# A change to a kernel

A Trainium2 kernel in raw Bass. Each change is traced through the code before it is run; then its result is given, and at the end why.

## The inputs

From the reference program:

~~~python
kernel_name = 'mk_seq_postln_d2_jaxref_r8_2346e7'
~~~

The reference program's inputs, by name, type and shape:

~~~text
L0_attn_x: float32 [4, 512, 128]
L0_attn_A_log: float32 [1, 1, 64]
L0_attn_Dmat: float32 [64, 128]
L0_attn_W_in: float32 [256, 128]
L0_attn_b_in: float32 [256]
L0_attn_W_xp: float32 [64, 128]
L0_attn_b_xp: float32 [64]
L0_attn_W_out: float32 [128, 128]
L0_attn_b_out: float32 [128]
L0_attn_gamma: float32 [128]
L0_attn_beta: float32 [128]
L0_ffn_gate_w: float32 [64, 128]
L0_ffn_gate_bias: float32 [64]
L0_ffn_Wg: float32 [64, 88, 128]
L0_ffn_Wu: float32 [64, 88, 128]
L0_ffn_Wd: float32 [64, 128, 88]
L0_ffn_Sg: float32 [176, 128]
L0_ffn_Su: float32 [176, 128]
L0_ffn_Sd: float32 [128, 176]
L1_attn_Wq: float32 [128, 128]
L1_attn_bq: float32 [128]
L1_attn_Wk: float32 [128, 128]
L1_attn_bk: float32 [128]
L1_attn_Wv: float32 [128, 128]
L1_attn_bv: float32 [128]
L1_attn_Wo: float32 [128, 128]
L1_attn_bo: float32 [128]
L1_ffn_k0: bool [256, 512]
L1_ffn_k1: bool [512, 512]
L1_ffn_k2: bool [512, 128]
L1_ffn_s0: float32 []
L1_ffn_s1: float32 []
L1_ffn_s2: float32 []
~~~

## The kernel

This version passes the check below. Parts that the changes do not touch are left out, as marked.

~~~python
from contextlib import ExitStack
import concourse.bass as bass
from concourse import mybir
P = 128
ALU = mybir.AluOpType
ACT = mybir.ActivationFunctionType
F32 = mybir.dt.float32
BF16 = mybir.dt.bfloat16
U8 = mybir.dt.uint8
U32 = mybir.dt.uint32
I32 = mybir.dt.int32
AX_X = mybir.AxisListType.X
EPS = 1e-5
ROUTED_SCALE = 2.5
HEADS = 16
# ... lines 16 to 22 stand in the diff
    T = B * L
    NT = T // P
    TB = L // P
    S = dmat.shape[0]
    E = gate_w.shape[1]
    EG = E // GROUPS
    I2 = w_gu.shape[2]
    I = I2 // 2
    KI = 96
    TILES = (NT // 2, NT // 2)
    FIRST = (0, TILES[0])
    BODY = 16
    BLOCKS = [-(-(n * P * TOP_K + E * (P - 1)) // (P * BODY)) * BODY for n in TILES]
    BODIES = [n // BODY for n in BLOCKS]
    NB = sum(BLOCKS)
    MINGLED = NT - BODIES[0] - 2
    NPAIR = NB // 2
# ... lines 40 to 44 left out
    AHEAD_ROWS = (TOP_K, TOP_K)
    HD = M // HEADS
    HG = 4
    GB = HEADS // HG
    NGR = B * GB
    SCALE = float(M) ** -0.5
# ... lines 51 to 60 left out
    MINE = TILES[0] - 2
# ... lines 62 to 74 left out
    PLACE = {chunk: n for n, chunk in enumerate(CHUNKS)}
# ... lines 76 to 90 left out
    with ExitStack() as ctx:
        def sb(name, shape, dt=F32):
            return ctx.enter_context(nc.sbuf_tensor(name, shape, dt))
        def sem(name):
            return ctx.enter_context(nc.semaphore(name))
# ... lines 96 to 106 left out
        rstd = sb("rstd", [P, NT])
        minus_half = sb("minus_half", [P, TB])
        idf = sb("idf", [P, P])
        idb = sb("idb", [P, P], BF16)
        marks = sb("marks", [P, 2], BF16)
        w_in_s = sb("w_in_s", [P, 2 * M])
        w_xp_s = sb("w_xp_s", [P, S])
        dmat_s = sb("dmat_s", [P, M])
        w_out_s = sb("w_out_s", [P, M])
        gamma_s, beta_s = sb("gamma_s", [P, 1]), sb("beta_s", [P, 1])
        b_in_s = sb("b_in_s", [P, 2])
        b_xp_s, decay = sb("b_xp_s", [P, 1]), sb("decay", [P, 1])
        b_qk_s = sb("b_qk_s", [P, 2])
        rows = sb("rows", [P, 3, M])
        bias_row = sb("bias_row", [P, E])
        gate_s = sb("gate_s", [P, E])
        sc = sb("sc", [P, NT, E])
# ... lines 124 to 143 stand in the diff
        tab = sb("tab", [1, AHEAD + NB], I32)
        dst = sb("dst", [P, NT, TOP_K])
        idx = sb("idx", [P, NT, TOP_K], U32)
        wk = sb("wk", [P, NT, TOP_K])
        wsum = sb("wsum", [P, TOP_K])
        picked = g1[:].rearrange("p t g a -> p (t g a)").rearrange("p (k e) -> p k e", e=E)
        sg = sb("sg", [P, 2, 2, I])
        hm = sb("hm", [P, 2, 2, KI])
        hmT = sb("hmT", [P, 2, 2, P])
        xbT = sb("xbT", [P, 2, 2, P])
        wsh_s = sb("wsh_s", [P, 2 * I2])
        wshd_s = sb("wshd_s", [P, 2, M])
        w_qkv_s = sb("w_qkv_s", [P, 3 * M])
        w_o_s = sb("w_o_s", [P, M])
        kb = sb("kb", [P, 2, F], U8)
        kb1 = sb("kb1", [P, FC, F], U8)
        kb2 = sb("kb2", [P, FC, M], U8)
# ... lines 161 to 167 left out
        spare = slice(half, half + 3 * TOP_K * M)
# ... lines 169 to 172 left out
        gb = big[:, 2:4].rearrange("p a (s k m) -> p (a s) k m", k=TOP_K, m=M)
        gb2 = arena[:, spare].rearrange("p (s k m) -> p s k m", k=TOP_K, m=M)
        late_slot = big[:, 1, T - TOP_K * M:T].rearrange("p (k m) -> p k m", m=M)
# ... lines 176 to 184 left out
        assert FC * L == T and 2 * hidden_parts + T <= half and 2 * hidden_parts <= E * M and hidden_parts <= 2 * T
        xp = arena[:, 0:hidden_parts].bitcast(BF16).rearrange("p (c n) -> p c n", c=NP)
        pair = big[:, 2:4].rearrange("p a n -> p (a n)")
        h1, h2 = ([a.bitcast(BF16).rearrange("p (c k n) -> p c k n", c=NP, k=FC) for a in two] for two in
                  ((arena[:, hidden_parts:2 * hidden_parts], arena[:, E * I2:E * I2 + hidden_parts]),
                   (arena[:, E * I2 + hidden_parts:E * I2 + 2 * hidden_parts], pair[:, 0:hidden_parts])))
        hid, rest = (a.rearrange("p (c n) -> p c n", c=FC) for a in (big[:, 0], arena[:, 2 * hidden_parts:2 * hidden_parts + T]))
        qf, qr, oT = (t[:].rearrange("p t e -> p (t e)").rearrange("p (o n) -> p o n", o=2) for t in (sc, ra, ch))
        parts = places[:].rearrange("p a n -> p (a n)").rearrange("p (o c n) -> p o c n", o=2, c=NP)
        vs = keep[:].rearrange("p t e -> p (t e)").rearrange("p (k m h c) -> p k m h c", k=2, m=TB, h=HG)
        mx = sb("mx", [P, 2, HG * TB])
        mr = sb("mr", [P, 2, HG * TB])
        mp = sb("mp", [P, 2, P // (HG * TB), HG * TB], BF16)
        zeros = sb("zeros", [P, 4 * M])
        mT = sb("mT", [NP * HG * TB, 2, P], BF16)
        rc = sb("rc", [P, TB, HG])
        untouched = -(-HG * L // (2 * min(I2, M)))
# ... lines 202 to 210 stand in the diff
                return gb[:, t % 4]
            return late_slot if n % 4 == 3 else gb2[:, n % 4]
        ps = ctx.enter_context(nc.psum_tensor("ps", [P, 8, 512], F32))
        xd, od = ([nc.dram_tensor(f"{n}{f}", (BLOCKS[f] * P, M), F32, kind="Internal").ap() for f in range(2)] for n in ("xd", "od"))
        scr = [nc.dram_tensor(f"scr{o}", (B, PARTS[o], HD, HEADS, L), BF16, kind="Internal").ap() for o in range(2)]
        s_idf = sem("s_idf")
        s_x = [sem(f"s_x{q}") for q in range(B)]
        s_w, s_wx, s_wo, s_we, s_wa = sem("s_w"), sem("s_wx"), sem("s_wo"), sem("s_we"), sem("s_wa")
        s_one, s_below = sem("s_one"), sem("s_below")
        s_idb, s_const, s_decay = sem("s_idb"), sem("s_const"), sem("s_decay")
        s_st, s_rstd, s_v, s_p, s_xn = sem("s_st"), sem("s_rstd"), sem("s_v"), sem("s_p"), sem("s_xn")
        s_tr, s_trs = sem("s_tr"), sem("s_trs")
        s_xz, s_xzs, s_u, s_h = sem("s_xz"), sem("s_xzs"), sem("s_u"), sem("s_h")
# ... lines 224 to 230 stand in the diff
        rows_back, comb, summed, s_wk = sem("rows_back"), sem("comb"), sem("summed"), sem("s_wk")
        xt_ready, x_copied, s_sh = sem("xt_ready"), sem("x_copied"), sem("s_sh")
        gu_ready, sg_ready, hm_ready = sem("gu_ready"), sem("sg_ready"), sem("hm_ready")
        th_ready, th_copied, d_ready, acc_done = sem("th_ready"), sem("th_copied"), sem("d_ready"), sem("acc_done")
        s_qk, s_qks, s_part, s_split = sem("s_qk"), sem("s_qks"), sem("s_part"), sem("s_split")
        s_pw = [sem(f"s_pw{o}") for o in range(2)]
        s_stk = [sem(f"s_stk{r}") for r in range(2 * GB)]
        s_blank, s_vv, s_vvs = sem("s_blank"), sem("s_vv"), sem("s_vvs")
        stack_ready = sem("stack_ready")
        s1_ready, s1_free, split_done = sem("s1_ready"), sem("s1_free"), sem("split_done")
        mT_ready, mT_copied, max_in = sem("mT_ready"), sem("mT_copied"), sem("max_in")
        s2_ready, exp_ready, pv_done = sem("s2_ready"), sem("exp_ready"), sem("pv_done")
        vs_ready, o_evac, o_turn, o_norm = sem("vs_ready"), sem("o_evac"), sem("o_turn"), sem("o_norm")
        rc_done, s_vs = sem("rc_done"), sem("s_vs")
        s_pr, s_kf, s_f, s_fs, s_out, s_r = sem("s_pr"), sem("s_kf"), sem("s_f"), sem("s_fs"), sem("s_out"), sem("s_r")
        s_fo, s_hid, s_rest, s_mid, s_xp = sem("s_fo"), sem("s_hid"), sem("s_rest"), sem("s_mid"), sem("s_xp")
        block = ctx.enter_context(nc.Block())
# ... lines 248 to 269 left out
        def _(sp):
# ... lines 271 to 273 left out
            for dst, src in ((decay[0:S], a_log), (decay[S:2 * S], a_log), (gamma_s[:], gamma), (beta_s[:], beta),
                             (w_in_s[:], w_in), (b_in_s[:], b_in)):
                sp.dma_start(dst, src).then_inc(s_w, 16)
            for dst, src in ((w_xp_s[:], w_xp), (b_xp_s[0:S], b_xp), (b_xp_s[S:2 * S], b_xp), (dmat_s[0:S], dmat),
                             (dmat_s[S:2 * S], dmat)):
                sp.dma_start(dst, src).then_inc(s_wx, 16)
            for dst, src in ((w_out_s[:], w_out), (rows[:, 0], b_out.broadcast_to([P, M])),
                             (gate_s[:], gate_w), (bias_row[:], gate_bias.broadcast_to([P, E]))):
                sp.dma_start(dst, src).then_inc(s_wo, 16)
            def clear_rows(f):
                sp.dma_start(xd[f].rearrange("(p b c) m -> p b (c m)", p=P, c=4),
                             zeros[:].unsqueeze(1).broadcast_to([P, BLOCKS[f] // 4, 4 * M])).then_inc(s_zero[f], 16)
            sp.wait_ge(s_zeros, 1)
# ... lines 287 to 292 left out
            sp.dma_start(arena[I:KI, E * I2:E * (I2 + M)].rearrange("p (a n) -> p a n", n=4 * M),
                         zeros[I:KI].unsqueeze(1).broadcast_to([KI - I, E // 4, 4 * M])).then_inc(s_we, 16)
            clear_rows(1)
            for dst, src in ((rows[:, 1], b_v.broadcast_to([P, M])), (rows[:, 2], b_o.broadcast_to([P, M])),
                             (w_qkv_s[:], w_qkv), (w_o_s[:], w_o), (b_qk_s[:], b_qk), (s_row[:], s012.broadcast_to([P, 3])),
                             (kb[:], k0.rearrange("(a p) n -> p a n", p=P)), (kb1[:], k1.rearrange("(c p) n -> p c n", p=P)),
                             (kb2[:], k2.rearrange("(c p) n -> p c n", p=P))):
                sp.dma_start(dst, src).then_inc(s_wa, 16)
            for f in range(2):
                sp.wait_ge(s_eid, f + 1)
                for c in range(COLS[f]):
                    at, n = AHEAD + f * BLOCKS[0] + P * c, min(P, BLOCKS[f] - P * c)
                    sp.dma_start(tab[0:1, at:at + n], eid[0:n, f * COLS[0] + c:f * COLS[0] + c + 1]).then_inc(s_tab, 16)
            for r in range(AHEAD_ROWS[0]):
                sp.wait_ge(s_sc[0][r], 16 * (TILES[0] * TOP_K // AHEAD_ROWS[0]))
# ... lines 308 to 312 left out
            def quad_out(r, body, dst, at):
                sp.wait_ge(acc_done, body * 8 + (2 * r + 4))
                sp.dma_start(dst[:, bass.ds(at, 1)].rearrange("p a j m -> p (a j) m"), ob[:, r]).then_inc(stq[r], 16)
            def quads(body, src, at, dst, store):
                for r in range(4):
                    quad_in(r, body, src, at + r)
                    if r >= 2:
                        quad_out(r - 2, body, dst, store + (r - 2))
                    else:
                        quad_out(r + 2, body - 1, dst, store + (r - 2))
# ... lines 323 to 331 left out
            for r in range(AHEAD_ROWS[1]):
                sp.wait_ge(s_sc[1][r], 16 * (TILES[1] * TOP_K // AHEAD_ROWS[1]))
# ... lines 334 to 347 left out
            sp.wait_ge(d_ready, NT + (BLOCKS[0] + untouched * TILES[1]) // 2)
# ... lines 349 to 382 left out
        @block.gpsimd
        def _(pool):
            pn = [0]
            def own(ins):
                pn[0] += 1
                ins.then_inc(s_p, 1)
                pool.wait_ge(s_p, pn[0])
            def rstd_of(k):
                pool.wait_ge(s_st, k + 1)
                q = k % B
                r = rstd[:, TB * q:TB * q + TB]
                own(pool.tensor_scalar(r, mv[:, TB * q:TB * q + TB, 1], EPS, None, ALU.add))
                pool.tensor_tensor(r, r, minus_half[:], ALU.pow).then_inc(s_rstd, 1)
            own(pool.memset(minus_half[:], -0.5))
            own(pool.memset(zeros[:], 0.0))
            pool.sem_inc(s_zeros, 1)
# ... lines 399 to 421 stand in the diff
            own(pool.affine_select(out=marks[:], in_=marks[:], pattern=[[0, 2]], compare_op=ALU.is_ge, fill=0.0, base=-KM,
                                   channel_multiplier=1))
            pool.sem_inc(s_below, 1)
            for q in range(B, 2 * B):
# ... lines 426 to 434 stand in the diff
                        if n >= flying:
                            pool.wait_ge(s_sc[f][n % flying], 16 * (n // flying))
                        pool.indirect_dma_start(out=xd[f], out_offset=bass.IndirectOffsetOnAxis(ap=idx[:, t, k:k + 1], axis=0),
                                                in_=xt[:, t], in_offset=None).then_inc(s_sc[f][n % flying], 16)
            own(pool.memset(vs, 0.0))
            own(pool.memset(vs[:, :, :, :, HD:HD + 1], 1.0))
            pool.sem_inc(s_vs, 1)
            def bring(f, t, slot, first=0, last=TOP_K):
                for k in range(first, last):
                    if t >= 1:
                        pool.wait_ge(g_in[k], 16 * t)
                    pool.indirect_dma_start(out=slot[:, k], out_offset=None, in_=od[f],
                                            in_offset=bass.IndirectOffsetOnAxis(ap=idx[:, t, k:k + 1], axis=0)).then_inc(g_in[k], 16)
            def landed(t):
                for k in range(TOP_K):
                    pool.wait_ge(g_in[k], 16 * (t + 1))
            def sum_rows(t):
# ... lines 452 to 454 left out
                own(pool.tensor_tensor(slot, slot, wk[:, t].unsqueeze(2).broadcast_to([P, TOP_K, M]), ALU.mult))
                for n in (4, 2, 1):
                    own(pool.tensor_tensor(slot[:, 0:n], slot[:, 0:n], slot[:, n:2 * n], ALU.add))
                own(pool.tensor_tensor(tmp[:, t], slot[:, 0], xb[:, t], ALU.add))
# ... lines 459 to 462 left out
            for t in range(TILES[0]):
                if t >= 4:
                    pool.wait_ge(comb, TOP_K * (t - 3))
# ... lines 466 to 472 left out
                bring(0, t, gb[:, t % 4], 5, TOP_K)
# ... lines 474 to 478 left out
            bring(1, FIRST[1], back_slot(FIRST[1]))
            rstd_of(2 * B + 1)
            for t in range(FIRST[1] + 1, NT):
# ... lines 482 to 484 left out
                bring(1, t, back_slot(t), 2, TOP_K)
                sum_rows(t - 1)
            sum_rows(NT - 1)
            def qk_parts(b):
                for o in range(2):
                    pool.wait_ge(s_qks, 2 * b + o + 1)
                    own(pool.tensor_tensor(qr[:, o], qf[:, o], parts[:, o, 0], ALU.subtract))
                    own(pool.tensor_copy(parts[:, o, 1], qr[:, o]))
                    pool.tensor_tensor(parts[:, o, 2], qr[:, o], parts[:, o, 1], ALU.subtract).then_inc(s_part, 1)
# ... lines 494 to 498 left out
            own(pool.tensor_scalar(upper, kb[:, 0], 2.0, None, ALU.mult))
            own(pool.tensor_scalar(lower, kb[:, 1], 2.0, None, ALU.mult))
            own(pool.tensor_tensor(w0, upper, lower, ALU.subtract))
            own(pool.tensor_scalar(w1, kb1[:], 2.0, -1.0, ALU.mult, ALU.add))
            own(pool.tensor_scalar(w2, kb2[:], 2.0, -1.0, ALU.mult, ALU.add))
            pool.tensor_scalar(s_row[:, 0:2], s_row[:, 0:2], 2.0, None, ALU.mult).then_inc(s_kf, 1)
            pool.wait_ge(s_xn, 3 * B)
            pool.tensor_tensor(xb[:], xt[:], rows[:, 2:3].broadcast_to([P, NT, M]), ALU.add).then_inc(s_xb, 1)
            for q in range(3 * B, 4 * B - 1):
                rstd_of(q)
            for n, (b, layer, c) in enumerate(CHUNKS[:-1]):
# ... lines 510 to 515 left out
            for a, (lo, hi) in enumerate(ENDS):
# ... lines 517 to 520 left out
        def _(act):
# ... lines 522 to 527 left out
            def turned(k, dst, **how):
                act.wait_ge(s_tr, k + 1)
                act.activation(dst, ps[:, k % B, :], ACT.Identity, **how).then_inc(s_trs, 1)
            for b in range(B):
                turned(b, xT[:, L * b:L * b + L], scale=gamma_s[:], bias=beta_s[:])
            for o, (dst, f) in enumerate(((xpT, ACT.Silu), (zT, ACT.Sigmoid))):
                for b in range(B):
                    act.wait_ge(s_xz, B * o + b + 1)
                    act.activation(dst[:, b], ps[:, 4 + b, :], f, bias=b_in_s[:, o:o + 1]).then_inc(s_xzs, 1)
            for a in range(2):
# ... lines 538 to 540 left out
                act.activation(sc[:, NT // 2 * a:NT // 2 * (a + 1), :], ps[:, 4 + a, :].rearrange("p (t e) -> p t e", e=E),
# ... lines 542 to 549 left out
            def act_pair(s, u, earlier=0, beside=None):
# ... lines 551 to 558 left out
                if beside is not None:
                    beside(s)
# ... lines 561 to 585 left out
            def blank(i, o):
                top, at = ((P, 0), (KI, E * I2))[o]
                cols = HG * L // 2
                ins = act.activation(arena[64:top, at + cols * i:at + cols * i + cols], marks[64:top].bitcast(F32).broadcast_to([top - 64, cols]), ACT.Copy)
# ... lines 590 to 593 left out
            act.wait_ge(d_ready, NT + (BLOCKS[0] + untouched * TILES[1]) // 2)
            def beside(s):
                what, b = WITH_PAIRS.get(s, ("", 0))
                if what == "x":
                    turn_in(b, beside_pairs(s))
                elif what:
                    qk_in(b, "qk".index(what), beside_pairs(s))
            for s in range(EARLY, NPAIR + DN):
                act_pair(s, s % 8, 0, beside)
# ... lines 603 to 635 left out
            def hidden(n, cols=slice(0, L)):
                b, layer, c = CHUNKS[n]
                act.wait_ge(s_f, n + 1)
                act.activation((h1, h2)[layer][b % 2][:, 0, c, cols], ps[:, n % FC, cols], ACT.Relu, scale=s_row[:, layer:layer + 1])
                if n >= FC:
                    act.wait_ge(s_rest, n - FC + 1)
                act.activation(hid[:, n % FC, cols], ps[:, n % FC, cols], ACT.Relu, scale=s_row[:, layer:layer + 1]).then_inc(s_hid, 1)
            def act_group(i, k):
                for mt in range(1, TB):
                    if isinstance(i, int) and i == 0 and mt == 1:
                        act.wait_ge(summed, TILES[0] - MINE)
# ... lines 647 to 667 left out
            act.wait_ge(comb, TOP_K * MINE)
# ... lines 669 to 685 left out
            for lo, hi in ENDS:
                hidden(len(CHUNKS) - 1, slice(lo, hi))
        @block.vector
        def _(v):
            vn = [0]
            def own(ins):
                vn[0] += 1
                ins.then_inc(s_v, 1)
                v.wait_ge(s_v, vn[0])
# ... lines 695 to 701 left out
            def normalise(dst, src, k):
# ... lines 703 to 705 left out
                for t in range(TB * q, TB * q + TB):
                    ins = v.tensor_scalar(dst[:, t], src[:, t], mv[:, t, 0:1], rstd[:, t:t + 1], ALU.subtract, ALU.mult)
                ins.then_inc(s_xn, 1)
            v.memset(dst[0:1], 1.0).then_inc(s_one, 1)
            own(v.memset(cnt[:, 0:2], 0.0))
# ... lines 711 to 722 left out
            for j in range(B // 2):
                v.wait_ge(s_u, 2 * j + 2)
                own(v.tensor_scalar(uT[:, j], ps[:, j, :], b_xp_s[:], None, ALU.add))
                v.tensor_tensor_scan(hT[:, j], decay[:].broadcast_to([P, L]), uT[:, j], 0.0, ALU.mult, ALU.add).then_inc(s_h, 1)
            for b in range(B):
                v.wait_ge(s_y, b + 1)
                v.wait_ge(s_xzs, B + b + 1)
                v.tensor_tensor(ysT[:, :, b], ps[:, 4 + b, :], zT[:, b], ALU.mult).then_inc(s_ys, 1)
            def add_mixer(q):
                v.wait_ge(s_yo, q + 1)
                own(v.scalar_tensor_tensor(out=tmp[:, TB * q:TB * q + TB], in0=xt[:, TB * q:TB * q + TB], scalar=2.0,
                                           in1=ps[:, q].rearrange("p (t m) -> p t m", m=M), op0=ALU.mult, op1=ALU.add))
# ... lines 735 to 737 left out
            normalise(xt, tmp, B)
            normalise(xt, tmp, B + 1)
            add_mixer(2)
            add_mixer(3)
            v.wait_ge(s_const, 1)
            def shared(t):
                if t < NT:
                    v.wait_ge(sg_ready, t + 1)
                    v.tensor_tensor(hm[:, t % 2, :, 0:I], sg[:, t % 2], ps[:, 2 + t % 2, I2:2 * I2].rearrange("p (a i) -> p a i", a=2),
                                    ALU.mult).then_inc(hm_ready, 1)
                if t >= 2:
                    v.wait_ge(d_ready, t - 1)
                    v.tensor_tensor(xb[:, t - 2], ps[:, 6 + t % 2, 0:M], xt[:, t - 2], ALU.add).then_inc(s_sh, 1)
            def route(f):
                def beside(*steps):
                    if f == 1:
                        for t in steps:
# ... lines 755 to 761 stand in the diff
                c4 = fch.rearrange("p t (g a) -> p t g a", a=EG)
                m1, m2, m3, m4 = g1[:, ts], g2[:, ts], g3[:, ts], g4[:, ts]
                v.tensor_tensor(m1, c4[:, :, :, 0:4], c4[:, :, :, 4:8], ALU.max)
                own(v.tensor_tensor(m2, c4[:, :, :, 0:4], c4[:, :, :, 4:8], ALU.min))
                beside(0)
                r4, q4 = (a[:, :, 0:2 * GROUPS].rearrange("p t (g a) -> p t g a", a=2) for a in (fra, frb))
                v.tensor_tensor(m3, m1[:, :, :, 0:2], m1[:, :, :, 2:4], ALU.max)
                v.tensor_tensor(r4, m1[:, :, :, 0:2], m1[:, :, :, 2:4], ALU.min)
                own(v.tensor_tensor(q4, m2[:, :, :, 0:2], m2[:, :, :, 2:4], ALU.max))
                own(v.tensor_tensor(m4, r4, q4, ALU.max))
                beside(1)
                first, second, third = fra[:, :, 32:40], fra[:, :, 40:48], fra[:, :, 48:56]
                v.tensor_tensor(first, m3[:, :, :, 0], m3[:, :, :, 1], ALU.max)
                v.tensor_tensor(second, m3[:, :, :, 0], m3[:, :, :, 1], ALU.min)
                own(v.tensor_tensor(third, m4[:, :, :, 0], m4[:, :, :, 1], ALU.max))
# ... lines 777 to 856 stand in the diff
            own(v.tensor_scalar(cnt[:], cnt[:], ROUTED_SCALE, None, ALU.mult))
            own(v.tensor_tensor(rb[:], ra[:], cnt[:].unsqueeze(2).broadcast_to([P, NT, E]), ALU.mult))
            def weights_of(t, step):
                ts = bass.ds(t, 1)
                if step == 0:
                    v.tensor_tensor(picked, ch[:, ts].broadcast_to([P, TOP_K, E]),
                                    dst[:, ts].rearrange("p t k -> p (t k)").unsqueeze(2).broadcast_to([P, TOP_K, E]), ALU.is_equal).then_inc(s_wk, 1)
                    return
                v.wait_ge(s_wk, t * 4 + step)
                if step == 1:
                    v.tensor_tensor(picked, picked, rb[:, ts].broadcast_to([P, TOP_K, E]), ALU.mult).then_inc(s_wk, 1)
                elif step == 2:
                    v.tensor_reduce(wsum[:], picked, AX_X, ALU.add).then_inc(s_wk, 1)
                else:
                    v.tensor_copy(wk[:, ts].rearrange("p t k -> p (t k)"), wsum[:]).then_inc(s_wk, 1)
            def dve_pair(s, u):
                static = isinstance(s, int)
                if not static or GU <= s < NPAIR + GU:
                    v.wait_ge(sg_ready, s + (NT - GU + 1))
                    v.tensor_tensor(hm[:, (u - GU) % 2, :, 0:I], sg[:, (u - GU) % 2],
                                    ps[:, 2 + (u - GU) % 2, 0:2 * I2].rearrange("p (a i) -> p a i", a=2)[:, :, I:I2], ALU.mult).then_inc(hm_ready, 1)
# ... lines 878 to 880 left out
            def dve_body(t, s0, back=None):
                for u in range(8):
                    dve_pair(s0 + u, u)
                    if back is not None:
                        add_row(back, u)
                    if u % 2:
                        weights_of(t, u // 2)
            def add_row(t, k):
                if k >= 1:
                    v.wait_ge(comb, t * TOP_K + k)
                ts = bass.ds(t, 1)
                v.scalar_tensor_tensor(out=tmp[:, ts], in0=gb[:, bass.ds(t % 4, 1), k], scalar=wk[:, ts, k], in1=(tmp if k else xb)[:, ts],
                                       op0=ALU.mult, op1=ALU.add).then_inc(comb, 1)
# ... lines 894 to 898 left out
            def qk_part(b, o, step):
                if step == 0:
                    v.wait_ge(s_qks, 2 * b + o + 1)
                    v.tensor_tensor(qr[:, o], qf[:, o], parts[:, o, 0], ALU.subtract).then_inc(s_split, 1)
# ... lines 903 to 906 left out
                else:
                    v.tensor_tensor(parts[:, o, 2], qr[:, o], parts[:, o, 1], ALU.subtract).then_inc(s_part, 1)
# ... lines 909 to 912 left out
            for s in range(EARLY, NPAIR):
# ... lines 914 to 920 left out
                if s == EARLY:
                    v.wait_ge(comb, TOP_K * TB)
# ... lines 923 to 930 left out
            def v_in(b, bank):
                v.wait_ge(s_vv, b + 1)
                v.tensor_tensor(vt[:, GB * b:GB * b + GB].rearrange("p g m c -> p m g c"),
                                ps[:, bank].rearrange("p (m g c) -> p m g c", m=TB, g=GB),
                                rows[:, 1:2].rearrange("p a (g c) -> p a g c", g=GB).broadcast_to([P, TB, GB, HG * HD]),
                                ALU.add).then_inc(s_vvs, 1)
            def row_max(i, k, h, a):
                v.wait_ge(s1_ready, 2 * HG * i + (2 * h + a + 1))
                v.tensor_reduce(mx[:, k, TB * h + 2 * a:TB * h + 2 * a + 2], ps[:, 2 * a:2 * a + 2, :], AX_X,
# ... lines 940 to 945 left out
            def norm_out(i, k, step):
# ... lines 947 to 952 left out
                dst = otg[:, bass.ds(i // GB, 1), :, bass.ds(i % GB, 1), :].rearrange("p b m g (h c) -> p (b m) (g h) c", h=HG)
                v.tensor_tensor(dst, turnedv[:, :, :, 0:HD], rc[:].unsqueeze(3).broadcast_to([P, TB, HG, HD]),
                                ALU.mult).then_inc(o_norm, 1)
            def split_max(i, k, step):
                nm, r = mx[:, k], mr[:, k]
                if step == 0:
# ... lines 959 to 961 left out
                    v.scalar_tensor_tensor(out=mp[:, k, 0], in0=nm, scalar=-1.0, in1=zeros[:, 0:HG * TB], op0=ALU.mult, op1=ALU.add).then_inc(s_r, 1)
                elif step == 1:
                    v.wait_ge(s_r, 3 * i + 1)
                    v.scalar_tensor_tensor(out=r, in0=nm, scalar=-1.0, in1=mp[:, k, 0], op0=ALU.mult, op1=ALU.subtract).then_inc(s_r, 1)
# ... lines 966 to 968 left out
                else:
                    v.wait_ge(s_r, 3 * i + 3)
                    v.tensor_tensor(mp[:, k, 2], r, mp[:, k, 1], ALU.subtract).then_inc(split_done, 1)
            def dve_group(i, k):
                ahead = not isinstance(i, int) or i + 2 < NGR
                after = not isinstance(i, int) or i + 1 < NGR
                for h in range(HG):
                    for a in range(2):
# ... lines 977 to 980 left out
                        if isinstance(i, int):
# ... lines 982 to 985 left out
                            for b, i0 in ((1, 0), (2, 4)):
                                for n, place in enumerate(PARTS_AT):
# ... lines 988 to 1006 left out
            for h in range(HG):
                for a in range(2):
                    row_max(1, 1, h, a)
                    if h == 1 and a == 0:
                        v.wait_ge(summed, TILES[0] - MINE)
# ... lines 1012 to 1021 left out
            def add_x(q):
                v.wait_ge(s_pr, q + 1)
                own(v.tensor_tensor(tmp[:, TB * q:TB * q + TB], ps[:, q if q < B - 1 else 7].rearrange("p (t m) -> p t m", m=M),
                                    xb[:, TB * q:TB * q + TB], ALU.add))
                stats(tmp, q)
            def mlp_input(q):
                v.wait_ge(s_trs, INPUTS[q])
                cols = slice(L * q, L * q + L)
                own(v.tensor_tensor(qr[:, q % 2], xT[:, cols], xp[:, 0, cols], ALU.subtract))
                own(v.tensor_copy(xp[:, 1, cols], qr[:, q % 2]))
                v.tensor_tensor(xp[:, 2, cols], qr[:, q % 2], xp[:, 1, cols], ALU.subtract).then_inc(s_xp, 1)
            def last_part(n, a=0, cols=slice(0, L)):
# ... lines 1034 to 1036 left out
                v.tensor_tensor(h[:, 2, c, cols], rest[:, n % FC, cols], h[:, 1, c, cols], ALU.subtract).then_inc(s_fs, 1)
            def first_rest(n, a=0, cols=slice(0, L)):
# ... lines 1039 to 1042 left out
                v.tensor_tensor(rest[:, n % FC, cols], hid[:, n % FC, cols], (h1, h2)[layer][b % 2][:, 0, c, cols],
                                ALU.subtract).then_inc(s_rest, 1)
# ... lines 1045 to 1048 left out
            def add_mlp(q):
# ... lines 1050 to 1055 left out
                for a, src in enumerate(made):
                    cols = slice(TB * q + n * a, TB * q + n * a + n)
                    ins = v.scalar_tensor_tensor(out=tmp[:, cols], in0=src, scalar=s_row[:, 2:3], in1=xt[:, cols], op0=ALU.mult, op1=ALU.add)
# ... lines 1059 to 1102 left out
            first_rest(n, 0, slice(*ENDS[0]))
            first_rest(n, 1, slice(*ENDS[1]))
            last_part(n, 0, slice(*ENDS[0]))
            last_part(n, 1, slice(*ENDS[1]))
# ... lines 1107 to 1109 left out
        def _(pe):
# ... lines 1111 to 1139 left out
            for q in range(B):
                pe.matmul(ps[:, q, :], dst[0:1].rearrange("p t k -> p (t k)"), rows[0:1, 0:1].broadcast_to([1, TB, M]), start=True, stop=False)
# ... lines 1142 to 1148 left out
            def shared_expert():
                pe.wait_ge(s_we, 16 * 6)
                pe.wait_ge(s_lgs, 2)
                pe.wait_ge(s_idx, 1)
# ... lines 1153 to 1161 left out
                        pe.wait_ge(th_copied, t - 1)
                        if t >= 4:
                            pe.wait_ge(s_sh, t - 3)
                        for a in range(2):
                            ins = pe.matmul(ps[:, 6 + t % 2, 0:M], hmT[0:KI, t % 2, a], wshd_s[0:KI, a], start=(a == 0), stop=(a == 1))
                        ins.then_inc(d_ready, 1)
                pe.wait_ge(s_sh, NT)
            for f in range(2):
                for b in range(2 * f, 2 * f + 2):
                    pe.wait_ge(s_xn, B + b + 1)
                    turn(B + b, lambda t: xt[:, t])
                for t in range(HT):
                    if t % TB == 0:
                        pe.wait_ge(s_trs, B + 2 * f + t // TB + 1)
                    ins = pe.matmul(ps[:, 4 + f, E * t:E * t + E], xT[:, P * (HT * f + t):P * (HT * f + t) + P], gate_s[:],
                                    start=True, stop=True)
                ins.then_inc(s_lg, 1)
# ... lines 1179 to 1191 stand in the diff
                    pe.wait_ge(th_copied, s + (NT - DN + 1))
                    pe.wait_ge(acc_done, s - (DN - 1))
                    if copied is not None:
                        copied(s - 1)
                    for a in range(2):
                        ins = pe.matmul(ps[:, 6 + (u - DN) % 2, M * a:M * a + M], hmT[0:KI, (u - DN) % 2, a],
                                        wd_s[0:KI, bass.ds(expert(2 * (u - DN) + a), 1), :].rearrange("p a n -> p (a n)"), start=True, stop=True)
                    ins.then_inc(d_ready, 1)
                if beside is not None:
                    beside(s)
                if not static or TH <= s < NPAIR + TH:
                    pe.wait_ge(hm_ready, s + (NT - TH + 1))
                    for a in range(2):
                        ins = pe.transpose(ps[0:KI, 4 + (u - TH) % 2, P * a:P * a + P], hm[:, (u - TH) % 2, a], idf[:])
                    ins.then_inc(th_ready, 1)
                if not static or GU <= s < NPAIR + GU:
                    pe.wait_ge(x_copied, s - (GU - 1))
# ... lines 1209 to 1221 left out
            def pe_pairs(first, s0, pairs, beside=None, copied=None, last=None):
# ... lines 1223 to 1230 left out
                for u in range(pairs):
                    later = pairs == 8 and u in (1, 3, 5)
                    pe_pair(s0 + u, u, lambda b: ids[b], (lambda: load_ids(u // 2)) if later else None, beside, copied)
                    if last is not None:
                        last(s0 + u)
            pe.wait_ge(s_tab, 16 * sum(COLS))
            pe.wait_ge(s_idx, 2)
# ... lines 1238 to 1242 left out
            def turn_in(b, dst):
                pe.wait_ge(s_xn, 2 * B + b + 1)
                for t in range(TB):
                    ins = pe.transpose(dst[:, P * t:P * t + P], xt[:, TB * b + t], idf[:])
                ins.then_inc(s_tr, 1)
            def q_or_k(b, o, dst):
                pe.wait_ge(s_trs, 2 * B + b + 1)
                pe.wait_ge(s_qks, 2 * b + o)
                pe.matmul(dst, w_qkv_s[:, M * o:M * o + M], xT[:, L * b:L * b + L], start=True, stop=True).then_inc(s_qk, 1)
            def beside(s):
                what, b = WITH_PAIRS.get(s, ("", 0))
                if what:
                    pe.wait_ge(acc_done, s - (DN - 2))
                if what == "x":
                    turn_in(b, beside_pairs(s))
                elif what:
                    q_or_k(b, "qk".index(what), beside_pairs(s))
# ... lines 1260 to 1265 left out
            for body in range(EARLY // 8, EARLY // 8 + 2):
                pe_pairs(body * BODY, body * 8, 8, beside, beside_copied)
            def v_in(b, bank):
# ... lines 1269 to 1271 left out
                for t in range(TB):
                    ins = pe.matmul(ps[:, bank, P * t:P * t + P], xT[:, L * b + P * t:L * b + P * t + P], w_qkv_s[:, 2 * M:3 * M],
                                    start=True, stop=True)
                ins.then_inc(s_vv, 1)
            def head(i, h):
                if isinstance(i, int):
                    return slice(HG * (i % (2 * GB)) + h, HG * (i % (2 * GB)) + h + 1)
# ... lines 1279 to 1373 left out
            def out_in(b, dst):
                pe.wait_ge(o_norm, GB * (b + 1))
                for t in range(TB):
                    ins = pe.transpose(dst[:, P * t:P * t + P], ot[:, TB * b + t], idf[:])
                ins.then_inc(s_tr, 1)
            def project(b, dst):
                pe.wait_ge(s_trs, OUTS[b])
                for t in range(TB):
                    ins = pe.matmul(dst[:, P * t:P * t + P], xT[:, L * b + P * t:L * b + P * t + P], w_o_s[:], start=True, stop=True)
                ins.then_inc(s_pr, 1)
            def mlp_input(b, dst):
                pe.wait_ge(s_xn, 3 * B + b + 1)
                for t in range(TB):
                    ins = pe.transpose(dst[:, P * t:P * t + P], xt[:, TB * b + t], idf[:])
# ... lines 1388 to 1504 left out
~~~

## The check

Each version is built for the chip and then run in the instruction-level simulator with its race detector on. The run must end, and the outputs must be finite and agree with the reference within bounds. A version can fail by a data race, a semaphore race, a deadlock, NaN or inf, wrong values, a read of memory that it has not written, or a refusal by the build. The simulator fills memory that was never written with NaN and refuses most reads of bytes that still belong to an earlier tile. The race detector takes semaphore waits and drains, with what follows from them, as order. Queue order serves between TensorE's matmuls and transposes, except in the row-tile case below; on another engine it does not order a compute instruction's write after an earlier compute instruction's read, whatever the distance. It also counts as data races, when nothing orders them, two engines on one PSUM bank and 32-partition quadrant, reads included; two matmuls from different row tiles of one tiling mode into one bank and quadrant; and two Pool instructions in which different Q7 cores both read or both write the same 16 partitions, the cores being counted from each operand's start partition. A wait on an engine's compute instruction covers its earlier compute instructions. Most reads of SBUF or PSUM bytes last written under another tensor's name are refused, padding included.

## Change 1, to the kernel above

~~~diff
--- before.py
+++ after.py
@@ -16,7 +16,9 @@
 GROUPS = 8
 GROUPS_KEPT = 4
 TOP_K = 8
-TO_WHOLE = 12582912.0
+WHOLE_BLOCKS = 1.5 * 2.0 ** 30
+TAKEN = -(2.0 ** 126)
+CHOSEN = 2.0 ** 20
 def build(nc, x, a_log, dmat, w_in, b_in, w_xp, b_xp, w_out, b_out, gamma, beta,
           gate_w, gate_bias, w_gu, w_d, w_sh, w_shd, w_qkv, b_qk, b_v, w_o, b_o, k0, k1, k2, s012, ident, out):
     B, L, M = x.shape
@@ -124,20 +126,19 @@
         ch = sb("ch", [P, NT, E])
         ra = sb("ra", [P, NT, E])
         rb = sb("rb", [P, NT, E])
-        gs = sb("gs", [P, NT, GROUPS])
+        gs = sb("gs", [P, NT, GROUPS + GROUPS_KEPT])
+        gk = sb("gk", [P, NT, GROUPS + GROUPS_KEPT])
+        best, four = sb("best", [P, NT, 8]), sb("four", [P, NT, 8])
         g1, g2 = sb("g1", [P, NT, GROUPS, 4]), sb("g2", [P, NT, GROUPS, 4])
         g3, g4 = sb("g3", [P, NT, GROUPS, 2]), sb("g4", [P, NT, GROUPS, 2])
         top = sb("top", [P, NT, 8])
         cnt = sb("cnt", [P, NT])
-        before = sb("before", [P, GROUPS, GROUPS])
         keep = sb("keep", [P, NT, E])
         places = sb("places", [P, 3, E * NT], BF16)
-        selb, incb, exb = ([places[:, i, E * FIRST[f]:E * (FIRST[f] + TILES[f])].rearrange("p (e t) -> p e t", t=TILES[f])
-                            for f in range(2)] for i in range(3))
-        keep2 = [sb(f"keep2{f}", [P, E, TILES[f]], BF16) for f in range(2)]
+        selb = [places[:, 0, E * FIRST[f]:E * (FIRST[f] + TILES[f])].rearrange("p (t e) -> p t e", e=E) for f in range(2)]
         tri, onesb = sb("tri", [P, P], BF16), sb("onesb", [P, P], BF16)
-        ones_e = sb("ones_e", [P, E])
-        nblk, endb, baserow = sb("nblk", [P, E]), sb("endb", [P, E]), sb("baserow", [P, E])
+        back = sb("back", [P, E])
+        rows_of, ends = sb("rows_of", [P, E]), sb("ends", [P, E + 1])
         bnum = sb("bnum", [P, 2])
         ecmp = sb("ecmp", [P, E])
         eidf, eid = sb("eidf", [P, sum(COLS)]), sb("eid", [P, sum(COLS)], I32)
@@ -202,9 +203,6 @@
         assert untouched * TILES[1] <= BLOCKS[1] - BODY
         def beside_pairs(s):
             return ps[:, 6 + (s + 1) % 2, :]
-        def banks_of(f):
-            banks = -(-E * TILES[f] // 512)
-            return [slice(E // banks * c, E // banks * (c + 1)) for c in range(banks)]
         def back_slot(t):
             n = t - FIRST[1]
             if n < 0:
@@ -224,7 +222,8 @@
         s_y, s_ys, s_yo, s_xb = sem("s_y"), sem("s_ys"), sem("s_yo"), sem("s_xb")
         s_lg, s_lgs = sem("s_lg"), sem("s_lgs")
         s_zero = [sem(f"s_zero{f}") for f in range(2)]
-        s_zeros, s_cum, s_pos, s_idx, s_eid, s_tab = (sem(n) for n in ("s_zeros", "s_cum", "s_pos", "s_idx", "s_eid", "s_tab"))
+        s_zeros, s_sel, s_total, s_pos, s_first, s_idx, s_eid, s_tab = (
+            sem(n) for n in ("s_zeros", "s_sel", "s_total", "s_pos", "s_first", "s_idx", "s_eid", "s_tab"))
         ld, stq = ([sem(f"{n}{r}") for r in range(4)] for n in ("ld", "stq"))
         s_sc = [[sem(f"s_sc{f}{r}") for r in range(AHEAD_ROWS[f])] for f in range(2)]
         g_in = [sem(f"g_in{r}") for r in range(TOP_K)]
@@ -399,23 +398,20 @@
             own(pool.memset(mp[:], 0.0))
             own(pool.memset(hm[:], 0.0))
             own(pool.memset(hmT[:], 0.0))
-            own(pool.memset(keep[:], 1.0))
-            own(pool.memset(keep[:, :, 0:1], 0.0))
+            own(pool.memset(gs[:], TAKEN))
+            own(pool.memset(four[:], TAKEN))
+            own(pool.memset(back[:], -WHOLE_BLOCKS))
+            own(pool.memset(ends[:], 0.0))
             for q in range(B):
                 rstd_of(q)
-            for f in range(2):
-                own(pool.memset(keep2[f][:], 1.0))
-                own(pool.memset(keep2[f][:, :, 0:1], 0.0))
             own(pool.memset(tri[:], 1.0))
             own(pool.affine_select(out=tri[:], in_=tri[:], pattern=[[1, P]], compare_op=ALU.is_ge, fill=0.0, base=-1,
                                    channel_multiplier=-1))
+            own(pool.affine_select(out=tri[:], in_=tri[:], pattern=[[1, P]], compare_op=ALU.not_equal, fill=CHOSEN, base=0,
+                                   channel_multiplier=-1))
             own(pool.memset(onesb[:], 1.0))
-            own(pool.memset(ones_e[:], 1.0))
             own(pool.memset(tab[:], 0))
-            own(pool.iota(bnum[:], [[P, 2]], base=0, channel_multiplier=1, allow_small_or_imprecise_dtypes=True))
-            own(pool.memset(before[:], 1.0))
-            own(pool.affine_select(out=before[:], in_=before[:], pattern=[[1, GROUPS], [-1, GROUPS]], compare_op=ALU.is_ge,
-                                   fill=0.0, base=-1, channel_multiplier=0))
+            own(pool.iota(bnum[:], [[P * P, 2]], base=0, channel_multiplier=P, allow_small_or_imprecise_dtypes=True))
             pool.sem_inc(s_const, 1)
             own(pool.memset(arena[KI:P, E * I2:E * I2 + half], 0.0))
             own(pool.memset(marks[:], 1.0))
@@ -426,9 +422,11 @@
                 rstd_of(q)
             for f in range(2):
                 pool.wait_ge(s_zero[f], 16)
-                pool.wait_ge(s_idx, f + 1)
                 pool.wait_ge(s_xn, B + 2 * f + 2)
+                pool.wait_ge(s_first, f + 1)
                 for t in range(FIRST[f], FIRST[f] + TILES[f]):
+                    if t == FIRST[f] + 1:
+                        pool.wait_ge(s_idx, f + 1)
                     for k in range(TOP_K):
                         n = TOP_K * (t - FIRST[f]) + k
                         flying = AHEAD_ROWS[f]
@@ -755,7 +753,9 @@
                             shared(t)
                 n = TILES[f]
                 ts = slice(FIRST[f], FIRST[f] + n)
-                fsc, fch, fra, frb, fkeep, fgs, fcnt = sc[:, ts], ch[:, ts], ra[:, ts], rb[:, ts], keep[:, ts], gs[:, ts], cnt[:, ts]
+                fsc, fch, fra, frb = sc[:, ts], ch[:, ts], ra[:, ts], rb[:, ts]
+                fgs, fgk = gs[:, ts, 0:GROUPS], gk[:, ts, 0:GROUPS]
+                tiles = range(FIRST[f], FIRST[f] + n)
                 v.wait_ge(s_wo, 16 * 4)
                 v.wait_ge(s_lgs, f + 1)
                 own(v.tensor_tensor(fch, fsc, bias_row[:].unsqueeze(1).broadcast_to([P, n, E]), ALU.add))
@@ -777,80 +777,62 @@
                 beside(2)
                 own(v.tensor_tensor(second, second, third, ALU.max))
                 own(v.tensor_tensor(fgs, first, second, ALU.add))
-                a4 = fra.rearrange("p t (g j) -> p t g j", j=GROUPS)
-                b4 = frb.rearrange("p t (g j) -> p t g j", j=GROUPS)
-                other = fgs.unsqueeze(2).broadcast_to([P, n, GROUPS, GROUPS])
-                mine = fgs.unsqueeze(3).broadcast_to([P, n, GROUPS, GROUPS])
-                v.tensor_tensor(a4, other, mine, ALU.is_gt)
                 beside(3)
-                own(v.tensor_tensor(b4, other, mine, ALU.is_equal))
+                for t in tiles:
+                    ins = v.max(best[:, t], gs[:, t, 0:GROUPS])
+                own(ins)
                 beside(4)
-                own(v.tensor_tensor(b4, b4, before[:].unsqueeze(1).broadcast_to([P, n, GROUPS, GROUPS]), ALU.mult))
+                own(v.tensor_copy(four[:, ts, 0:GROUPS_KEPT], best[:, ts, 0:GROUPS_KEPT]))
                 beside(5)
-                own(v.tensor_tensor(fra, fra, frb, ALU.add))
+                for t in tiles:
+                    ins = v.match_replace(gk[:, t], four[:, t], gs[:, t], TAKEN)
+                own(ins)
                 beside(6)
-                own(v.tensor_reduce(fgs, a4, AX_X, ALU.add))
-                own(v.tensor_scalar(fgs, fgs, float(GROUPS_KEPT), None, ALU.is_lt))
-                own(v.tensor_tensor(c4, c4, fgs.unsqueeze(3).broadcast_to([P, n, GROUPS, EG]), ALU.mult))
+                own(v.scalar_tensor_tensor(out=c4, in0=fgk.unsqueeze(3).broadcast_to([P, n, GROUPS, EG]), scalar=TAKEN, in1=c4,
+                                           op0=ALU.is_equal, op1=ALU.mult))
                 beside(7)
-                for t in range(FIRST[f], FIRST[f] + n):
+                for t in tiles:
                     ins = v.max(top[:, t], ch[:, t])
                 own(ins)
                 beside(8)
-                eighth = top[:, ts, 7:8].broadcast_to([P, n, E])
-                v.tensor_tensor(fra, fch, eighth, ALU.is_gt)
                 beside(9)
-                own(v.tensor_tensor(frb, fch, eighth, ALU.is_equal))
+                for t in tiles:
+                    ins = v.match_replace(rb[:, t], top[:, t], ch[:, t], TAKEN)
+                own(ins)
                 beside(10)
-                own(v.tensor_reduce(fcnt, fra, AX_X, ALU.add))
                 beside(11)
-                own(v.tensor_scalar(fcnt, fcnt, -1.0, float(TOP_K), ALU.mult, ALU.add))
-                own(v.tensor_tensor_scan(fch.rearrange("p t e -> p (t e)"), fkeep.rearrange("p t e -> p (t e)"),
-                                         frb.rearrange("p t e -> p (t e)"), 0.0, ALU.mult, ALU.add))
-                beside(12)
-                own(v.tensor_tensor(fch, fch, fcnt.unsqueeze(2).broadcast_to([P, n, E]), ALU.is_le))
-                beside(13)
-                own(v.tensor_tensor(frb, frb, fch, ALU.mult))
-                beside(14)
-                own(v.tensor_tensor(selb[f].rearrange("p e t -> p t e"), fra, frb, ALU.add))
-                beside(15)
-                beside(16)
-                own(v.tensor_tensor_scan(incb[f].rearrange("p e t -> p (e t)"), keep2[f][:].rearrange("p e t -> p (e t)"),
-                                         selb[f].rearrange("p e t -> p (e t)"), 0.0, ALU.mult, ALU.add))
-                v.tensor_tensor(exb[f], incb[f], selb[f], ALU.subtract).then_inc(s_cum, 1)
-                beside(17)
-                own(v.tensor_tensor(fra, fra, frb, ALU.add))
-                v.wait_ge(s_pos, f + 1)
-                own(v.tensor_scalar(nblk[:], ps[:, 6 + f, 0:E], 1.0 / P, (P - 1) / (2.0 * P), ALU.mult, ALU.add))
-                own(v.tensor_scalar(nblk[:], nblk[:], TO_WHOLE, None, ALU.add))
-                own(v.tensor_scalar(nblk[:], nblk[:], -TO_WHOLE, None, ALU.add))
-                own(v.tensor_tensor_scan(endb[:], ones_e[:], nblk[:], 0.0, ALU.mult, ALU.add))
-                own(v.tensor_tensor(baserow[:], endb[:], nblk[:], ALU.subtract))
-                own(v.tensor_scalar(baserow[:], baserow[:], float(P), 1.0, ALU.mult, ALU.add))
-                banks = banks_of(f)
-                for c, es in enumerate(banks):
-                    width = es.stop - es.start
-                    ins = v.tensor_tensor(fch[:, :, es].rearrange("p t e -> p e t"),
-                                          ps[:, 4 + f + c, 0:width * n].rearrange("p (e t) -> p e t", t=n),
-                                          baserow[:, es].unsqueeze(2).broadcast_to([P, width, n]), ALU.add)
-                own(ins)
-                own(v.tensor_tensor(fch, fch, fra, ALU.mult))
-                for t in range(FIRST[f], FIRST[f] + n):
-                    ins = v.max(dst[:, t], ch[:, t])
-                own(ins)
-                v.tensor_scalar(idx[:, ts], dst[:, ts], -1.0, None, ALU.add).then_inc(s_idx, 1)
+                v.tensor_scalar(selb[f], frb, TAKEN, None, ALU.is_equal).then_inc(s_sel, 1)
                 if f == 0:
                     normalise(xt, tmp, B + 2)
                     normalise(xt, tmp, B + 3)
+                beside(12)
+                beside(13)
+                v.wait_ge(s_total, f + 1)
+                own(v.tensor_scalar(rows_of[:], ps[:, 6 + f, 0:E], (P - 1) / 2.0, WHOLE_BLOCKS, ALU.add, ALU.add))
+                beside(14)
+                own(v.tensor_tensor_scan(ends[:, 1:E + 1], back[:], rows_of[:], 0.0, ALU.add, ALU.add))
+                beside(15)
+                beside(16)
+                v.wait_ge(s_pos, f + 1)
+                own(v.tensor_tensor(fch, ps[:, 4 + f, 0:n * E].rearrange("p (t e) -> p t e", e=E),
+                                    ends[:, 0:E].unsqueeze(1).broadcast_to([P, n, E]), ALU.add))
+                beside(17)
+                own(v.max(dst[:, FIRST[f]], ch[:, FIRST[f]]))
+                v.tensor_scalar(idx[:, FIRST[f]], dst[:, FIRST[f]], -CHOSEN, None, ALU.add).then_inc(s_first, 1)
+                for t in tiles[1:]:
+                    ins = v.max(dst[:, t], ch[:, t])
+                own(ins)
+                rest_of = slice(FIRST[f] + 1, FIRST[f] + n)
+                v.tensor_scalar(idx[:, rest_of], dst[:, rest_of], -CHOSEN, None, ALU.add).then_inc(s_idx, 1)
                 for c in range(COLS[f]):
                     col = slice(f * COLS[0] + c, f * COLS[0] + c + 1)
-                    own(v.tensor_scalar(ecmp[:], endb[:], bnum[:, c:c + 1], None, ALU.is_le))
+                    own(v.tensor_scalar(ecmp[:], ends[:, 1:E + 1], bnum[:, c:c + 1], None, ALU.is_le))
                     own(v.tensor_reduce(eidf[:, col], ecmp[:], AX_X, ALU.add))
                     own(v.tensor_scalar(eid[:, col], eidf[:, col], float(E - 1), None, ALU.min))
                 v.sem_inc(s_eid, 1)
             route(0)
             route(1)
-            own(v.tensor_tensor(ra[:], ra[:], sc[:], ALU.mult))
+            own(v.scalar_tensor_tensor(out=ra[:], in0=rb[:], scalar=TAKEN, in1=sc[:], op0=ALU.is_equal, op1=ALU.mult))
             own(v.tensor_reduce(cnt[:], ra[:], AX_X, ALU.add))
             own(v.tensor_scalar(cnt[:], cnt[:], 1e-20, None, ALU.add))
             own(v.reciprocal(cnt[:], cnt[:]))
@@ -1179,13 +1161,16 @@
                 if f == 1:
                     shared_expert()
                 pe.wait_ge(s_const, 1)
-                pe.wait_ge(s_cum, f + 1)
-                for c, es in enumerate(banks_of(f)):
-                    cols = slice(es.start * TILES[f], es.stop * TILES[f])
-                    bank = ps[:, 4 + f + c, 0:cols.stop - cols.start]
-                    pe.matmul(bank, tri[:], selb[f].rearrange("p e t -> p (e t)")[:, cols], start=True, stop=False)
-                    pe.matmul(bank, onesb[:], exb[f].rearrange("p e t -> p (e t)")[:, cols], start=False, stop=True)
-                pe.matmul(ps[:, 6 + f, 0:E], onesb[:], incb[f][:, :, TILES[f] - 1], start=True, stop=True).then_inc(s_pos, 1)
+                pe.wait_ge(s_sel, f + 1)
+                n = TILES[f]
+                for t in range(n):
+                    ins = pe.matmul(ps[:, 6 + f, 0:E], onesb[:], selb[f][:, t], start=(t == 0), stop=(t == n - 1))
+                ins.then_inc(s_total, 1)
+                bank = ps[:, 4 + f, 0:n * E].rearrange("p (t e) -> p t e", e=E)
+                pe.matmul(bank, tri[:], selb[f], start=True, stop=False)
+                for t in range(n - 1):
+                    ins = pe.matmul(bank[:, t + 1:n], onesb[:], selb[f][:, t:t + 1].broadcast_to([P, n - 1 - t, E]), start=False, stop=(t == n - 2))
+                ins.then_inc(s_pos, 1)
             def pe_pair(s, u, expert, load=None, beside=None, copied=None):
                 static = isinstance(s, int)
                 if not static or DN <= s:
~~~

### Trace

1. The hunks, in order.
 - Constants: `TO_WHOLE` goes; `WHOLE_BLOCKS`, `TAKEN`, `CHOSEN` come.
 - Tensors: `gs` gains four columns. `gk`, `best`, `four`, `back`, `rows_of`, `ends` are new. `before`, `keep2`, `ones_e`, `nblk`, `endb`, `baserow`, `incb`, `exb` go. `selb` becomes (t e).
 - `banks_of` goes.
 - Semaphores: `s_cum` goes; `s_sel`, `s_total`, `s_first` come.
 - Pool setup: new memsets, a diagonal in `tri`, `bnum` in rows.
 - Pool scatter: waits `s_first`, then `s_idx` from the second tile.
 - `route`: groups and experts chosen with `max`/`match_replace`; new PSUM reads of banks 6+f and 4+f; `beside` calls moved.
 - After `route`: `ra` comes from `rb == TAKEN`.
 - TensorE: totals into bank 6+f first, then positions into bank 4+f.

2. Sizes. `ps[:, 4 + a, :]` viewed as "(t e)" over `NT // 2` tiles fills 512 columns. `beside` runs 0 to 17, and `shared(t)` writes `xb[:, t - 2]`, so index 15 is the last and NT must be at least 16. In the old code the wait `pe.wait_ge(s_sh, NT)` could be met by at most 16 increments, so NT = 16, TILES = (8, 8) and E = 64. One bank holds a half, as the new code assumes.

3. First use of new names. `gs[:]`, `four[:]`, `back[:]`, `ends[:]` are set by `own(pool.memset(...))` ahead of `pool.sem_inc(s_const, 1)`. Vector has `v.wait_ge(s_const, 1)` before `route(0)`. `best`, `gk`, `rows_of` are written before they are read, each followed by `own`. This closes.

4. Does group choice work? `four` holds four best sums and four TAKEN. `gs[:, t]` is 8 sums and four TAKEN fillers. `match_replace` sets four groups to TAKEN and spends the four TAKEN keys on fillers or equal values. `gk == TAKEN` then keeps exactly four groups. With `rb`, eight experts become TAKEN and `selb` is their 0/1 mask. Sound.

5. Does rounding work? Near 1.5·2^30 the fp32 spacing is 2^(30-23) = 128. Count 0 gives 63.5, rounding to 0; count 1 gives 64.5, rounding to 128; count 128 gives 191.5, rounding to 128; count 129 gives 192.5, rounding to 256. No tie occurs. The scan forms (back + state) + rows_of; all terms are multiples of 128 below 2^31, hence exact. `ends[:, 0]` is 0. `ends <= bnum` with bnum = 128·block matches the old compare in blocks.

6. Are positions right? `tri` is 1 where column exceeds partition and 2^20 on the diagonal, exact in bf16. The product gives earlier selected tokens plus 2^20 where selected. Each later matmul adds tile t into tiles t+1..7: t=0 covers 7 tiles, t=3 covers 4, t=6 covers one and stops. `start=True` is only on the full-bank matmul, so by the Trainium skill's PSUM page the rest accumulate onto set bits. Unselected entries stay far below 2^20, so `max` yields the eight chosen rows, and subtracting CHOSEN gives the row. `weights_of` still compares `ch` with `dst` uniquely.

7. Half 0 ordering. Vector: `s_sel` becomes 1, two `normalise` calls run (`beside` is inert when f = 0), then `v.wait_ge(s_total, 1)`. TensorE at f = 0 skips `shared_expert()`, waits `s_const` and `s_sel >= 1`, and increments `s_total` then `s_pos`. Vector reads bank 6 while TensorE may write bank 4: different banks. `shared_expert` reuses bank 6 only after `pe.wait_ge(s_idx, 1)`, which follows the vector reads. Half 0 completes, and `s_first`, `s_idx`, `s_eid` each reach 1.

8. Half 1 ordering: can `s_total` reach 2 while vector waits for it? TensorE at f = 1 executes, in program order:
 `if f == 1: shared_expert()`, then `pe.wait_ge(s_sel, f + 1)`, then the totals with `ins.then_inc(s_total, 1)`.
 The end of `shared_expert` is `pe.wait_ge(s_sh, NT)`, that is 16, outside the tile loop.
 The increments of `s_sh` come from `shared(t)` under `if t >= 2`, one per call: `beside(2)` gives 1, `beside(10)` gives 9, `beside(13)` gives 12, `beside(17)` gives 16.

9. Vector at f = 1 executes `beside(0)` to `beside(11)`, increments `s_sel` to 2, executes `beside(12)` and `beside(13)`, and meets `v.wait_ge(s_total, f + 1)` with value 2. At that moment `s_sh` can be at most 12. `beside(14)`, placed after `rows_of`, and 15, 16, 17 all lie behind this wait.
 TensorE therefore cannot pass `s_sh >= 16`, so the second `s_total` increment is never issued. Each queue waits on the other.
 The replaced code had `beside(17)` ahead of `v.wait_ge(s_pos, f + 1)`, which let `shared_expert` finish first.

10. Could something else break the cycle? `s_total` has one incrementing site, in the TensorE loop after `shared_expert()`, reaching only 1 from half 0. For `s_sh`, the printed site is `shared`, called only through `beside`. The unprinted lines 1153 to 1161 sit inside `shared_expert`'s loop on the same TensorE queue and cannot carry the later matmul past the final wait. Even earlier, TensorE's d-stage matmuls for tiles from 14 on, and transposes for the last tiles, need `hm_ready` from `shared(14)` and `shared(15)`, also behind the vector wait. The cycle does not depend on the schedule.

11. Remaining places. Scatter of tile FIRST waits `s_first`, whose increment follows that tile's idx write; later tiles wait `s_idx`. The remaining idx write touches other columns, so those close. New vector operands have at most one PSUM input each; the `fch` add takes `ends` from SBUF. The TensorE operands are bf16 SBUF with at most 512 output columns. No unsupported operand or memory is evident.

12. Weighing. The arithmetic, the first writes and half 0 close. The certain fault is the half 1 wait: vector holds at `s_total >= 2` with four `shared` steps unissued, and TensorE holds inside `shared_expert` needing them. No earlier race or wrong value was found. The forecast is a deadlock.

Verdict before the run: it deadlocks (chance of passing: 3 in 100).

### Result

The version was refused by the build.

~~~text
AssertionError: scalar_tensor_tensor: in0 lowers to [[192, 128], [12, 8], [1, 8], [0, 8]], which has 3 free dimensions of more than one element; the compiler back end takes at most two besides the partition dimension (contiguous dimensions merge: slice or rearrange the operand so that they do, or issue one scalar_tensor_tensor per outer index) (the compiler back end: "ScalarTensorTensor instruction requires 2D or 3D inputs")
  line 1488, in kernel: build(nc, **args, out=out)
  line 686, in build: @block.vector
  line 833, in _: route(0)
  line 791, in route: own(v.scalar_tensor_tensor(out=c4, in0=fgk.unsqueeze(3).broadcast_to([P, n, GROUPS, EG]), scalar=TAKEN, in1=c4,
~~~

## Trying a fix

The message rejects `in0` of the new `scalar_tensor_tensor` in `route(0)`: `[[192, 128], [12, 8], [1, 8], [0, 8]]` has three free dimensions, and the compiler back end takes two. Row 192 is 16 tiles of 12 columns in `gk`. `fgk` takes 8 of those 12, so tiles and groups cannot merge, and the broadcast adds a third dimension. The change's fused mask line set this off. The mask needs a form that admits three: the passing version gave `tensor_tensor` its unmergeable operand `other`. A flag in place by `tensor_scalar`, then a product, takes two instructions instead of one per tile. The other new `scalar_tensor_tensor`, on whole `ra`, `rb` and `sc`, merges. Steps 8 to 10 found a second fault: `beside(14)` to `beside(17)` must precede the `s_total` wait.

~~~diff
--- before.py
+++ after.py
@@ -789,6 +789,6 @@
                 own(ins)
                 beside(6)
-                own(v.scalar_tensor_tensor(out=c4, in0=fgk.unsqueeze(3).broadcast_to([P, n, GROUPS, EG]), scalar=TAKEN, in1=c4,
-                                           op0=ALU.is_equal, op1=ALU.mult))
+                own(v.tensor_scalar(fgk, fgk, TAKEN, None, ALU.is_equal))
+                own(v.tensor_tensor(c4, c4, fgk.unsqueeze(3).broadcast_to([P, n, GROUPS, EG]), ALU.mult))
                 beside(7)
                 for t in tiles:
@@ -808,14 +808,14 @@
                 beside(12)
                 beside(13)
+                beside(14)
+                beside(15)
+                beside(16)
+                beside(17)
                 v.wait_ge(s_total, f + 1)
                 own(v.tensor_scalar(rows_of[:], ps[:, 6 + f, 0:E], (P - 1) / 2.0, WHOLE_BLOCKS, ALU.add, ALU.add))
-                beside(14)
                 own(v.tensor_tensor_scan(ends[:, 1:E + 1], back[:], rows_of[:], 0.0, ALU.add, ALU.add))
-                beside(15)
-                beside(16)
                 v.wait_ge(s_pos, f + 1)
                 own(v.tensor_tensor(fch, ps[:, 4 + f, 0:n * E].rearrange("p (t e) -> p t e", e=E),
                                     ends[:, 0:E].unsqueeze(1).broadcast_to([P, n, E]), ALU.add))
-                beside(17)
                 own(v.max(dst[:, FIRST[f]], ch[:, FIRST[f]]))
                 v.tensor_scalar(idx[:, FIRST[f]], dst[:, FIRST[f]], -CHOSEN, None, ALU.add).then_inc(s_first, 1)
~~~

The flag and product give the same 0/1 mask, each followed by `own`, and `gk` is not read again in that half. All 16 `s_sh` increments now come before the wait for `s_total`, so TensorE can leave `shared_expert()`. No tile or semaphore is added. The build stopped early in `route`, so a later operand, or the partial-bank accumulation with its flags, may still be refused or read wrongly. A pass is likelier than not. Chance of passing: 73 in 100.

The patched version passed the check.

The run confirms that the patched `route` builds, ends and agrees with the reference; the patched version was not run on a chip. The mask edit cures the refusal while keeping the new choice of groups and experts. Moving `beside(14)` to `beside(17)` gives up interleaving these four steps with the row sums and positions. That move rests on the trace's cycle, since no run tested it alone.

## Why change 1 failed

The rule comes from the message: `scalar_tensor_tensor` takes at most two free dimensions of more than one element besides the partition. Before the change `gs` had only eight columns per tile, so groups and tiles merged, and the masking multiplied with `tensor_tensor`, which takes three free dimensions for this multiply, as the patched version's run shows.

On a chip. The build refuses this version, so no program exists and nothing reaches a chip.

The trace in hindsight. Step 11 went wrong: "No unsupported operand or memory is evident." It checked PSUM inputs and dtypes but never counted the dimensions of the operands of the new `scalar_tensor_tensor`. Step 4 judged the group choice only by its values. The code removed there did the same masking with `tensor_scalar` and `tensor_tensor`, which was a hint that the fusion needed its own check. Step 12 then forecast a run-time fault, although a build refusal precedes any run.

The deadlock of steps 8 to 10 follows from the printed code, provided that no left-out line increments `s_sh`, but no run showed it: the build refused the version that had it, and the patched version no longer has that order of waits.

To carry over. For any `scalar_tensor_tensor`, write out each operand's step and count pairs, merge what is contiguous, and check that at most two free dimensions remain. Here eight of twelve columns over eight tiles, with a zero-step broadcast, left three.
